# A change to a kernel

A Trainium2 kernel in raw Bass. Each change is traced through the code before it is run; then its result is given, and at the end why.

## The inputs

From the reference program:

~~~python
kernel_name = 'mk_early_fusion_embed_d1_tok_img768_r4_3b362c'
~~~

The reference program's inputs, by name, type and shape:

~~~text
x: float32 [8, 3, 128, 128]
x_txt: int32 [8, 128]
itok_BS_0_4999: int32 [8, 128]
mask_BS_i0_1: int32 [8, 128]
pos_BS: int32 [8, 128]
L0_tok_patch_w: float32 [192, 3, 16, 16]
L0_tok_patch_b: float32 [192]
L0_tok_ln_g: float32 [192]
L0_tok_ln_b: float32 [192]
L0_tok_qkv_w: float32 [192, 576]
L0_tok_qkv_b: float32 [576]
L0_tok_proj_w: float32 [192, 192]
L0_tok_proj_b: float32 [192]
L0_tok_ff1_w: float32 [192, 768]
L0_tok_ff1_b: float32 [768]
L0_tok_ff2_w: float32 [768, 192]
L0_tok_ff2_b: float32 [192]
L0_txt_word_table: float32 [30522, 192]
L0_txt_domain_table: float32 [1250, 128]
L0_txt_pos_table: float32 [128, 192]
L0_txt_type_table: float32 [2, 192]
L0_txt_proj_w: float32 [192, 128]
L0_txt_proj_b: float32 [192]
L0_txt_ln_gamma: float32 [192]
L0_txt_ln_beta: float32 [192]
L0_attn_ln1_g: float32 [192]
L0_attn_ln1_b: float32 [192]
L0_attn_attn_qkv_w: float32 [192, 576]
L0_attn_attn_qkv_b: float32 [576]
L0_attn_attn_proj_w: float32 [192, 192]
L0_attn_attn_proj_b: float32 [192]
L0_attn_ssm_qkv_w: float32 [192, 576]
L0_attn_ssm_qkv_b: float32 [576]
L0_attn_ssm_out_w: float32 [192, 192]
L0_attn_ssm_out_b: float32 [192]
L0_attn_ssm_ln_g: float32 [192]
L0_attn_ssm_ln_b: float32 [192]
L0_attn_out_w: float32 [192, 192]
L0_attn_out_b: float32 [192]
L0_attn_mlp_w1: float32 [192, 768]
L0_attn_mlp_b1: float32 [768]
L0_attn_mlp_w2: float32 [768, 192]
L0_attn_mlp_b2: float32 [192]
L0_attn_lnm_g: float32 [192]
L0_attn_lnm_b: float32 [192]
L0_ffn_gate_w: float32 [16, 192]
L0_ffn_shared_wg: float32 [2, 192, 768]
L0_ffn_shared_wu: float32 [2, 192, 768]
L0_ffn_shared_wd: float32 [2, 768, 192]
L0_ffn_wg: float32 [16, 192, 768]
L0_ffn_wu: float32 [16, 192, 768]
L0_ffn_wd: float32 [16, 768, 192]
~~~

## The kernel

This version passes the check below. Parts that the changes do not touch are left out, as marked.

~~~python
import numpy as np
import concourse.bass as bass
from concourse import mybir
from contextlib import ExitStack
F32 = mybir.dt.float32
I32 = mybir.dt.int32
U32 = mybir.dt.uint32
ALU = mybir.AluOpType
ACT = mybir.ActivationFunctionType
AX = mybir.AxisListType
B = 8
IMG = 64
TXT = 128
L = IMG + TXT
D = 192
# ... lines 16 to 21 stand in the diff
HG = NH // 4
NI = B * IMG
IT = NI // 128
PAIRS = B // 2
PT = 2 * L
TP = PT // 128
NT = PAIRS * TP
NTOK = B * L
E_R, E_S = 16, 2
NE = E_R + E_S
TOPK = 2
RF = TOPK * NTOK // 128
RP = E_R // 2
RT = RF + RP
RR = RP
FR = RF // RR
RK = FR + 1
SLOTS = RF + 2 * RP
HALF = 64
NEG = -10000.0
WINDOW = 64
CH = L // 3
# ... lines 44 to 68 left out
for _name, _n in [("patch_b", D), ("out_b", D)]:
# ... lines 70 to 72 left out
def build(nc, a, out):
    ctx = ExitStack()
    with ctx:
        def sb(name, shape, dt=F32):
            return ctx.enter_context(nc.sbuf_tensor(name, shape, dt))
        def sem(name):
            return ctx.enter_context(nc.semaphore(name))
        ident = sb("ident", [128, 128])
        ones = sb("ones", [1, 512])
# ... lines 82 to 92 left out
        w_rdn2 = sb("w_rdn2", [128, FM, D])
        w_so = sb("w_so", [128, 3, D])
        w_out = sb("w_out", [128, 3, D])
        w_pt = sb("w_pt", [128, 2, D])
        w_po = sb("w_po", [128, 3, D])
        b_v = sb("b_v", [128, 2 * D])
        b_so = sb("b_so", [128, D])
        b_m2 = sb("b_m2", [128, D])
        parity = sb("parity", [128, 4])
        q_be = sb("q_be", [128, 3])
        phi_b = sb("phi_b", [128, 6])
        const_b = sb("const_b", [128, 2])
        const_all = sb("const_all", [128, 2, 128])
        const = sb("const", [128, D])
        eps_sum = sb("eps_sum", [128, 24])
        w_m2 = sb("w_m2", [128, FM, D])
        w_gate = sb("w_gate", [128, 2, E_R])
        minus_half = sb("minus_half", [128, 4])
        zeros = sb("zeros", [128, D])
        carrier = sb("carrier", [128, 1])
        carrier_p = sb("carrier_p", [128, 1])
        carrier_a = sb("carrier_a", [128, 16])
# ... lines 115 to 120 stand in the diff
        ones_sq = sb("ones_sq", [128, 128])
        steps = sb("steps", [128, 2 * NT])
        slot_no = sb("slot_no", [1, SLOTS])
        st = sb("st", [128, TP, 6])
        st_in = sb("st_in", [128, IT + B, 6])
        mv_in = sb("mv_in", [128, IT + B, 2])
        ve_in = sb("ve_in", [128, IT + B])
        rs_in = sb("rs_in", [128, IT + B])
        mv = sb("mv", [128, 4, 2])
        ve = sb("ve", [128, 4])
        rs = sb("rs", [128, 4])
        PS = ctx.enter_context(nc.psum_tensor("PS", [128, 8, 512], F32))
        ld_const = sem("ld_const")
        ld_patch = sem("ld_patch")
        ld_tok = sem("ld_tok")
        ld_txt = sem("ld_txt")
        ld_attn = sem("ld_attn")
        ld_moe = sem("ld_moe")
        ld_idx = sem("ld_idx")
        gathered = [sem(f"gathered{b}") for b in range(4)]
# ... lines 141 to 146 stand in the diff
            p_ve1 p_rs1 p_x p_ve2 p_rs2 p_z p_zT p_xn
            pj_mm q_even q_odd k_out phi_r phi_e phi_c phi_s phi v_mm v_out vi_copy su_mm v_row vi_row
            s_mm l_mm ab_read max_out exp_out pT_mm pT_out pv_mm lo_mm o_soft o_lin oT_mm
            aT_mm aT_out set_b fold_mm fold_a fold_v pool_step
            so_mm so_read c_ve1 c_rs1 c_z1 z1_mm z1_out out_mm x2_read c_ve2 c_rs2 c_z2 z2_mm z2_out
            up_mm up_out dn_mm c_hx h2_read c_ve3 c_rs3 c_x3 c_x3T c_x3s c_lg c_ls c_ex
            d_m d_cnt d_slot zeroed scattered
            e_up e_sg e_gu e_dn e_acc o_done
            r_w0 r_w1 r_w2 r_w3 r_d0 r_d1 r_d2 r_d3 r_hT r_ht r_x0 r_x1 r_xT r_xe r_g r_sg r_u r_h r_y r_ye r_st0 r_st1""".split()
        S = {n: sem(n) for n in names}
        scr = ExitStack()
        def tb(name, shape, dt=F32):
            return scr.enter_context(nc.sbuf_tensor(name, shape, dt))
        w_tff1 = tb("w_tff1", [128, 3, 3, 128])
        w_tff2 = tb("w_tff2", [128, FM, D])
        w_tproj = tb("w_tproj", [128, 3, 128])
        b_ff2 = tb("b_ff2", [128, D])
        h1T = tb("h1T", [128, FM, NI])
        xT = tb("xT", [128, 2, NI])
        y1T = tb("y1T", [128, 2, NI])
        words = tb("words", [128, B, D])
        aTA = tb("aTA", [128, 2, NI])
        ptA = tb("ptA", [128, HP, 128])
        w_patch = tb("w_patch", [128, FM, D])
        patches = tb("patches", [128, FM, NI])
        place = tb("place", [128, B * TXT], I32)
        place_hot = tb("place_hot", [128, B, TXT])
        kind = tb("kind", [2, B * TXT], I32)
        kind_hot = tb("kind_hot", [2, B, TXT])
        dom = tb("dom", [128, B, 128])
        w_txt = tb("w_txt", [128, D])
        w_pos = tb("w_pos", [128, D])
        w_kind = tb("w_kind", [2, D])
        b_kind = tb("b_kind", [2, D])
        domT = tb("domT", [128, B, 128])
# ... lines 182 to 189 left out
        zA = tb("zA", [128, IT, D])
        oA = tb("oA", [128, IT, D])
# ... lines 192 to 201 left out
        w_sgu = sb("w_sgu", [128, E_S, 3, FF])
# ... lines 203 to 233 left out
        before = tb3("before", [128, NT, E_R])
# ... lines 235 to 270 left out
        def row(name, n=D):
            return rows[0:1, ROWS[name]:ROWS[name] + n]
# ... lines 273 to 279 left out
        def normal_at(t):
            p, k = divmod(t, TP)
            return p if k == 0 else IT + 2 * p + k - 1
        def head_rows(g, r, linear):
            first = (32 * (r // 2) if not linear else 64 + 32 * (r // 2)) if g == 2 else 64 * g + 32 * (r // 2)
            return slice(first, first + 32), 2 if g == 2 else (1 if linear else 0)
# ... lines 286 to 305 left out
        def slots_of(r, k):
            first = [r * FR + k] if k < FR else [r * 2 + RF, r * 2 + (RF + 1)]
            return [slice(i, i + 1) if isinstance(i, int) else bass.ds(i, 1) for i in first]
# ... lines 309 to 319 left out
        def _(sp):
            for dst, name in ((w_patch, "w_patch"), (patches, "patches")):
                sp.dma_start(dst[:, :, :], a[name]).then_inc(ld_patch, 16)
            for dst, name in ((ident, "ident"), (cols, "cols"), (rows, "rows")):
                sp.dma_start(dst[:, :], a[name]).then_inc(ld_const, 16)
            sp.dma_start(place[:, :], a["place"].broadcast_to([128, B * TXT])).then_inc(ld_txt, 16)
            sp.dma_start(kind[:, :], a["kind"].broadcast_to([2, B * TXT])).then_inc(ld_txt, 16)
            for dst, name in ((w_txt, "w_txt"), (w_pos, "w_pos"), (w_kind, "w_kind"), (b_kind, "b_kind"), (gam_txt, "gam_txt"), (bet_txt, "bet_txt")):
                sp.dma_start(dst[:, :], a[name]).then_inc(ld_txt, 16)
            sp.dma_start(w_tff1[:, :, :, :], a["w_tff1"]).then_inc(ld_tok, 16)
            sp.dma_start(w_tqk[:, :, :, :], a["w_tqk"]).then_inc(ld_tok, 16)
            for dst, name in ((pe_tab, "pe_tab"), (w_tff2, "w_tff2"), (w_tv, "w_tv"), (w_tproj, "w_tproj")):
                sp.dma_start(dst[:, :, :], a[name]).then_inc(ld_tok, 16)
            sp.dma_start(b_ff2[:, :], a["b_ff2"]).then_inc(ld_tok, 16)
            for dst, name in ((w_qk, "w_qk"), (w_m1, "w_m1")):
                sp.dma_start(dst[:, :, :, :], a[name]).then_inc(ld_attn, 16)
            for dst, name in ((w_v, "w_v"), (w_so, "w_so"), (w_out, "w_out"), (w_pt, "w_pt"),
                              (w_m2, "w_m2"), (w_gate, "w_gate"), (rank, "rank")):
                sp.dma_start(dst[:, :, :], a[name]).then_inc(ld_attn, 16)
            for dst, name in ((causal, "causal"), (keep, "keep"), (parity, "parity"), (b_v, "b_v"), (b_so, "b_so"), (b_m2, "b_m2")):
                sp.dma_start(dst[:, :], a[name]).then_inc(ld_attn, 16)
            for dst, name in ((earlier, "earlier"), (steps, "steps"), (slot_no, "slot_no")):
                sp.dma_start(dst[:, :], a[name]).then_inc(ld_moe, 16)
            sp.wait_ge(S["p_zT"], 4)
            for e in range(E_S):
                sp.dma_start(w_sgu[:, e, :, :], a["shared_gu"][e]).then_inc(ld_moe, 16)
                sp.dma_start(w_sdn[:, e, :, :], a["shared_wd"][e]).then_inc(ld_moe, 16)
# ... lines 347 to 352 stand in the diff
                    sp.dma_start(gate_up(k, h), a["wgu"][bass.ds(e, 1)].rearrange("o p c n -> p (o c) n")).then_inc(S[f"r_w{k}"], 16)
            sp.wait_ge(S["d_slot"], 2)
            for k in range(FR):
                load_weights(0, k)
            sp.wait_ge(S["scattered"], 16 * TOPK * NT)
            def load(i, n, j, r, k):
                static = isinstance(i, int)
                if not static or i >= 2:
                    sp.wait_ge(S["r_xT"], i - 1)
                sp.dma_start(xs[:, j:j + 1, :], x_tiles[rows_of(r, k)].rearrange("o p d -> p o d")).then_inc(S[f"r_x{j}"], 16)
                if static and i == 1:
                    sp.wait_ge(S["e_dn"], 4 * EARLY)
                    load_weights(0, FR)
                if not static or i >= FR and i + 1 < RT:
                    sp.wait_ge(S["r_u"], i - 2)
                    load_weights(r + (k + 1) // RK, (k + 1) % RK)
            in_order(sp, load)
            for i in range(NT):
                sp.wait_ge(S["o_done"], i + 1)
                p, t = divmod(i, TP)
                if t == 0:
                    for k in range(2):
                        sp.dma_start(out[2 * p + k, 0:IMG, :], acc[IMG * k:IMG * k + IMG, i, :]).then_inc(stored, 16)
                else:
                    sp.dma_start(out[2 * p + t - 1, IMG:L, :], acc[:, i, :]).then_inc(stored, 16)
            sp.wait_ge(stored, 16 * 2 * B)
        @block.gpsimd
        def _(pool):
            pool.dma_start(ids[:, :, :], a["ids"]).then_inc(ld_idx, 16)
            pool.memset(ones[:, :], 1.0).then_inc(set_up, 1)
# ... lines 383 to 394 left out
            for i in range(IT):
# ... lines 396 to 398 left out
            def text_gain(b):
# ... lines 400 to 402 left out
                pool.tensor_tensor(h_sb[:, IT + b, :], words[:, b, :], bet_txt[:, :], ALU.add).then_inc(S["h_txt"], 1)
# ... lines 404 to 415 left out
            for y, eps in enumerate((0.0, 1e-4)):
# ... lines 417 to 422 left out
            norm_power(0, 1, slice(IT, IT + B))
            norm_power(0, 2, slice(IT, IT + B))
            for i in range(IT + 1):
                if i < IT:
# ... lines 427 to 433 left out
            def phi(p, k):
                at = 4 * p + k + 1
                chunk = 1 + k // 2
                half = slice(0, 128) if k < 2 else slice(DR, 128)
# ... lines 438 to 463 left out
            for q in range(PAIRS + 1):
# ... lines 465 to 477 left out
                if q == 0:
                    pool.wait_ge(S["p_z"], B + IT)
# ... lines 480 to 487 left out
                else:
# ... lines 489 to 491 left out
                    pool.tensor_tensor(hx[:, 1:TP, :], h_sb[:, IT + 2 * p:IT + 2 * p + 2, :], res[:, 1:TP, :], ALU.add
# ... lines 493 to 522 left out
        def _(act):
# ... lines 524 to 526 left out
            for k in range(2):
                act.wait_ge(S["t_dT"], k + 1)
                act.activation(domT[:, 4 * k:4 * k + 4, :], PS[:, 6 + k, :].rearrange("p (b t) -> p b t", b=4), ACT.Copy).then_inc(S["t_dc"], 1)
# ... lines 530 to 537 left out
            act.activation(y1T[:, 1, :], PS[:, 5, :], ACT.Identity, bias=col("tok_ff2_b", 1)).then_inc(S["a_y"], 1)
# ... lines 539 to 550 left out
            for i in range(IT):
# ... lines 552 to 560 left out
            outputs_out(IT - 1)
            act.activation(carrier_a[:, 15:16], minus_half[:, 0:1], ACT.Gelu_apprx_tanh)
            def text_out(n):
                act.wait_ge(S["p_zT"], n + 1)
                for c in range(2):
                    seqs = X[:, c, :].rearrange("p (b s) -> p b s", s=L)
# ... lines 567 to 569 left out
            def images_out(i, n, banks):
                act.wait_ge(S["p_zT"], 2 + min(i, 1) + 1)
                for c in range(2):
                    seqs = X[:, c, :].rearrange("p (b s) -> p b s", s=L)
# ... lines 574 to 594 left out
            def project_out(p, k, banks):
# ... lines 596 to 603 left out
                else:
                    keys_out(2, b, slice(0, DR))
                    even_queries(p, 2, a, slice(0, DR))
                    exponents(p, 2, a, slice(DR, 128))
                    exponents(p, 3, b, slice(DR, 128))
# ... lines 609 to 613 left out
            def weights(u, hh):
# ... lines 615 to 617 left out
                for t, at in enumerate((slice(0, 128), slice(128, 256), slice(256, SQ + 1))):
# ... lines 619 to 625 left out
            def attention_out(p):
# ... lines 627 to 632 left out
                act.activation(mix[DR:128, :], flat[DR:128, 3 * PT:4 * PT], ACT.Copy).then_inc(S["aT_out"], 1)
            def linear_turned(p):
                act.wait_ge(S["z1_mm"], p + 1)
                act.activation(zX[:, 1, :], PS[:, 7, 0:PT], ACT.Copy).then_inc(S["z1_out"], 1)
                act.activation(mix[0:DR, :], PS[0:DR, 6, 0:PT], ACT.Copy).then_inc(S["z1_out"], 1)
# ... lines 638 to 648 left out
            def inputs_turned(p):
                act.wait_ge(S["c_x3T"], p + 1)
                act.activation(X[:, :, PT * p:PT * p + PT], PS[:, 6:8, 0:PT], ACT.Copy).then_inc(S["c_x3s"], 1)
            def step(q, j):
# ... lines 653 to 656 left out
                if j == 1 and q == 0:
                    act.wait_ge(S["fold_mm"], 2)
                    act.activation(w_po[:, 0, :], PS[:, 5, 0:D], ACT.Copy).then_inc(S["fold_a"], 1)
                    act.activation(w_po[DR:128, 2, :], PS[DR:128, 6, 0:D], ACT.Copy).then_inc(S["fold_a"], 1)
# ... lines 661 to 698 left out
            def silu(first, last):
                for n in range(first, last + 1):
# ... lines 701 to 704 left out
            def silu_loop(first, rounds):
                with act.Fori(0, rounds) as r:
                    for k in range(2):
                        act.wait_ge(S["e_up"], r * 2 + (first + k + 1))
                        act.wait_ge(S["e_gu"], r * 2 + (first + k - 1))
                        act.activation(sg[:, (first + k) % 2, :], PS[:, (first + k) % 2, :], ACT.Silu).then_inc(S["e_sg"], 1)
# ... lines 711 to 746 left out
            def load_down(r, k):
                for h, at in enumerate(slots_of(r, k)):
# ... lines 749 to 768 left out
        def _(dve):
# ... lines 770 to 784 left out
            for i in range(IT):
                dve.wait_ge(S["patch_mm"], i + 1)
                statistics(PS[:, i, 0:D], i, 1e-5, st[:, 0, :], mv, ve).then_inc(S["a_ve"], 1)
            for i in range(IT):
# ... lines 789 to 796 left out
            dve.tensor_scalar(place_hot[:, :, :].rearrange("p b t -> p (b t)"), place[:, :], col("iota"), None, ALU.is_equal)
            dve.tensor_scalar(kind_hot[:, :, :].rearrange("p b t -> p (b t)"), kind[:, :], col("kind", 0, 2), None, ALU.is_equal)
            dve.tensor_tensor(w_kind[:, :], w_kind[:, :], b_kind[:, :], ALU.add).then_inc(S["t_hot"], 1)
            dve.wait_ge(S["a_zT"], IT)
# ... lines 801 to 824 left out
            dve.tensor_scalar(y1T[:, 0, :], PS[:, 4, :], col("tok_ff2_b", 0), None, ALU.add).then_inc(S["a_y"], 1)
# ... lines 826 to 833 left out
            def less_maximum(i):
                dve.wait_ge(S["a_s"], i + 1)
                sc = PS[:, 0:4, 0:HG * IMG].rearrange("p r (g k) -> p r g k", k=IMG)
                link(dve.reduce_max(mxA[:, :].rearrange("p (r g) -> p r g", r=4), sc, AX.X))
# ... lines 838 to 842 left out
            def tile_of(t):
                return TP * t if t < IT else TP * ((t - IT) // 2) + 1 + (t - IT) % 2
            def z_in(t):
                return zA[:, t, :] if t < IT else words[:, t - IT, :]
# ... lines 847 to 864 left out
            text_tiles = range(IT, IT + B)
# ... lines 866 to 871 left out
            for i in range(IT):
                if i + 1 < IT:
# ... lines 874 to 893 left out
            for c in range(2):
                dve.wait_ge(S["a_pj"], c + 1)
                dve.scalar_tensor_tensor(y1T[:, c, :], PS[:, 2 + c, :], pb2[:, c:c + 1], xT[:, c, :],
# ... lines 897 to 912 left out
            dve.tensor_scalar(w_po[0:DR, 2, :], w_out[0:DR, 2, :], col("ssm_ln_g", 0, DR), None, ALU.mult).then_inc(S["set_b"], 1)
# ... lines 914 to 924 left out
            for i in range(IT + 2):
                if i < IT:
                    image_sum(i)
                if 1 <= i <= IT:
# ... lines 929 to 941 left out
            def project_out(p, k, banks):
# ... lines 943 to 950 left out
                else:
                    odd_queries(2, a, slice(0, DR))
                    phi_linear(p, 2, a, slice(DR, 128))
                    dve.wait_ge(S["pj_mm"], 6 * p + 2 * k + 2)
                    phi_linear(p, 3, b, slice(DR, 128))
# ... lines 956 to 1017 left out
            def step(q, j):
                u, p = UNITS * q + j, q - 1
                if q < PAIRS:
# ... lines 1021 to 1027 left out
                    dve.reduce_max(nm[:, :, 0:2], sm[:, :, 0:256].rearrange("p h (t k) -> p h t k", t=2), AX.X, negate=True)
                    dve.reduce_max(nm[:, :, 2:3], sm[:, :, 256:SQ + 1].rearrange("p h (t k) -> p h t k", t=1), AX.X, negate=True
# ... lines 1030 to 1087 left out
            def gate_times_up(first, last):
                for n in range(first, last + 1):
# ... lines 1090 to 1124 left out
            link(dve.reduce_max(r1[:, 0, :], logits, AX.X))
# ... lines 1126 to 1128 left out
            link(dve.reduce_sum(r1[:, 1, :], lg[:, :, :], AX.X))
            link(dve.reciprocal(r1[:, 1, :], r1[:, 1, :]))
            link(dve.tensor_tensor(lg[:, :, :], lg[:, :, :], over(r1[:, 1, :]), ALU.mult))
            for k in range(TOPK):
                top, first, hot = r1[:, 2 + k, :], r1[:, 0, :], chosen[:, k, :, :]
                link(dve.reduce_max(top, lg[:, :, :], AX.X))
                link(dve.tensor_tensor(hot, lg[:, :, :], over(top), ALU.is_equal))
                link(dve.tensor_tensor(hot, hot, rank[:, :, :], ALU.mult))
                link(dve.reduce_max(first, hot, AX.X))
                link(dve.tensor_tensor(hot, rank[:, :, :], over(first), ALU.is_equal))
                gate_times_up(10 + k, 10 + k)
                if k == 0:
                    link(dve.scalar_tensor_tensor(lg[:, :, :], hot, -2.0, lg[:, :, :], ALU.mult, ALU.add))
# ... lines 1142 to 1161 left out
            link(dve.reduce_sum(tiles_of[:, :, :].rearrange("p k e -> p e k"), beyond[:, :, :].rearrange("p e (k n) -> p e k n", k=2), AX.X))
# ... lines 1163 to 1179 left out
            for k in range(TOPK):
                link(dve.tensor_tensor(pick[:, :, :], at_slot[:, :, :], chosen[:, k, :, :], ALU.mult))
                link(dve.reduce_sum(slot_f[:, k, :], pick[:, :, :], AX.X))
# ... lines 1183 to 1186 left out
            link(dve.reduce_sum(expert_f[:, 0, :], passed[:, :, :], AX.X))
# ... lines 1188 to 1217 left out
            add_routed(0, "o_done")
            add_shared(EARLY, range(4))
            gate_times_up(n + 6, n + 7)
            add_routed(1, "o_done")
            gate_times_up(n + 8, n + 10)
            dve.wait_ge(S["e_acc"], 4 * EARLY + 4)
            add_routed(2)
            gate_times_up(n + 11, n + 11)
            add_shared(EARLY + 1, range(4), "o_done")
        @block.tensor
        def _(pe):
            def accumulate(dst, pairs):
                for k, (lhs, rhs) in enumerate(pairs):
                    mm = pe.matmul(dst, lhs, rhs, start=(k == 0), stop=(k == len(pairs) - 1))
                return mm
            def turn_split(low, high, src):
                pe.transpose(low, src[:, 0:DM], ident[:, :])
                return pe.transpose(high, src[:, DR:D], ident[:, :])
            pe.wait_ge(set_up, 3)
            for _ in range(WARM):
                pe.matmul(PS[:, 7, 0:D], ones_sq[:, :], zeros[:, :], start=True, stop=True)
# ... lines 1239 to 1246 stand in the diff
                    mm = pe.transpose(PS[:, 6 + k, 128 * b:128 * b + 128], dom[:, 4 * k + b, :], ident[:, :])
                mm.then_inc(S["t_dT"], 1)
            for i in range(IT):
                pe.wait_ge(S["a_z"], i + 1)
                at = slice(128 * i, 128 * i + 128)
                turn_split(PS[:, 4, at], PS[:, 5, at], zA[:, i, :]).then_inc(S["a_zT"], 1)
            def text_terms(k):
                if k < 2:
                    pe.wait_ge(S["t_dc"], k + 1)
                    pe.wait_ge(S["t_hot"], 1)
# ... lines 1257 to 1265 stand in the diff
                pe.matmul(PS[:, b, :], w[:, k, 1, :], x[:, 1, :], start=True, stop=False, skip_group_check=True)
                pe.matmul(PS[:, a, :], w[DR:128, k, 2, :], x[DR:128, 1, :], start=False, stop=True, skip_group_check=True
                          ).then_inc(S[done], 1)
                pe.matmul(PS[:, b, :], w[0:DR, k, 2, :], x[0:DR, 0, :], start=False, stop=True, skip_group_check=True
                          ).then_inc(S[done], 1)
            def tok_up(src, base, bank0):
                for k in range(3):
                    if k == 2:
                        pe.wait_ge(S["a_h"], base + 2)
                    in_pairs(w_tff1, k, src, bank0 + 2 * k % 4, bank0 + 2 * k % 4 + 1, "a_ff1")
            text_terms(0)
            pe.wait_ge(ld_tok, 7 * 16)
            pe.wait_ge(S["a_x"], 2)
            tok_up(xT, 0, 0)
            for m in range(FM):
                pe.wait_ge(S["a_h"], m + 1)
                for c in range(2):
                    mm = pe.matmul(PS[:, 4 + c, :], w_tff2[:, m, DR * c:DR * c + 128], h1T[:, m, :], start=(m == 0), stop=(m == FM - 1),
                                   skip_group_check=True)
                    if m == FM - 1:
                        mm.then_inc(S["a_ff2"], 1)
            text_terms(1)
            pe.wait_ge(S["a_y"], 2)
            for g in range(HG):
# ... lines 1290 to 1292 left out
                in_pairs(w_tqk, g, y1T, (2 * g) % 4, (2 * g) % 4 + 1, "a_mm")
# ... lines 1294 to 1296 left out
            for c, rows_c in enumerate(REST):
                pe.matmul(PS[:, 4 + c, VB0:VB0 + 1], w_tproj[rows_c, 2, :],
                          cols[rows_c, COLS["tok_v_b"] + 1 - c:COLS["tok_v_b"] + 2 - c],
                          start=False, stop=True, skip_group_check=True).then_inc(S["a_pb"], 1)
            for k in range(2):
                for w in range(4 * k, 4 * k + 4):
                    for half in range(2):
                        pe.matmul(PS[64 * half:64 * half + 64, 4 + k, 96 * (w % 4):96 * (w % 4) + 96], y1T[:, 0, IMG * w:IMG * w + IMG],
                                  w_tv[:, 0, 96 * half:96 * half + 96], start=(w % 4 == 0), stop=False, skip_group_check=True)
            for k in range(2):
                for w in range(4 * k, 4 * k + 4):
                    for half in range(2):
                        mm = pe.matmul(PS[64 * half:64 * half + 64, 4 + k, 96 * (w % 4):96 * (w % 4) + 96],
                                       y1T[DR:128, 1, IMG * w:IMG * w + IMG], w_tv[DR:128, 1, 96 * half:96 * half + 96],
# ... lines 1311 to 1333 left out
            for i in range(IT):
                if i + 1 < IT:
# ... lines 1336 to 1339 left out
                for k in range(HP):
                    mm = pe.transpose(PS[:, 4 + k // 4, 128 * (k % 4):128 * (k % 4) + 128],
                                      pA[:, i % 2, 2 * k:2 * k + 2, :].rearrange("p h k -> p (h k)"), ident[:, :])
# ... lines 1343 to 1356 left out
            img_turn_outputs(IT - 1)
            pe.wait_ge(S["a_at"], IT)
            for c in range(2):
                pe.matmul(PS[:, 2 + c, :], w_tproj[:, c, :], aTA[:, c, :], start=True, stop=False, skip_group_check=True)
            for c, rows_c in enumerate(REST):
                pe.matmul(PS[:, 2 + c, :], w_tproj[rows_c, 2, :], aTA[rows_c, 1 - c, :], start=False, stop=True, skip_group_check=True
                          ).then_inc(S["a_pj"], 1)
            def turn_text(n):
                pe.wait_ge(S["p_z"], 4 * n + 4)
                if n >= 1:
                    pe.wait_ge(S["p_xn"], n)
                for b in range(4 * n, 4 * n + 4):
                    at = slice(128 * (b % 4), 128 * (b % 4) + 128)
                    mm = turn_split(PS[:, 0, at], PS[:, 1, at], words[:, b, :])
                mm.then_inc(S["p_zT"], 1)
            pe.wait_ge(S["a_x1"], 2)
            tok_up(y1T, FM, 2)
            turn_text(0)
            for i in range(IT):
                if i >= 2:
                    pe.wait_ge(S["h_img"], i - 1)
                at = slice(128 * i, 128 * i + 128)
                for m in range(FM):
                    if i == 0:
# ... lines 1381 to 1387 stand in the diff
            def turn_images(first, last, banks):
                for i in range(first, last + 1):
                    pe.wait_ge(S["p_z"], B + i + 1)
                    at = slice(128 * (i - first), 128 * (i - first) + 128)
                    mm = turn_split(PS[:, banks[0], at], PS[:, banks[1], at], zA[:, i, :])
                mm.then_inc(S["p_zT"], 1)
            pe.wait_ge(S["p_xn"], 2)
            turn_images(0, 0, (0, 1))
            def project(p, k, banks):
                at = slice(PT * p, PT * p + PT)
                a, b = banks
                pe.matmul(PS[:, a, 0:PT], w_qk[:, k, 0, :], X[:, 0, at], start=True, stop=False, skip_group_check=True)
                pe.matmul(PS[:, b, 0:PT], w_qk[:, k, 1, :], X[:, 1, at], start=True, stop=False, skip_group_check=True)
                pe.matmul(PS[:, a, 0:PT], w_qk[DR:128, k, 2, :], X[DR:128, 1, at], start=False, stop=True, skip_group_check=True
                          ).then_inc(S["pj_mm"], 1)
                pe.matmul(PS[:, b, 0:PT], w_qk[0:DR, k, 2, :], X[0:DR, 0, at], start=False, stop=True, skip_group_check=True
                          ).then_inc(S["pj_mm"], 1)
            def project_values(p, s, banks):
                a, b = banks
                first = PT * p + L * s
                head, tail = slice(first, first + 128), slice(first + CH, first + L)
                pe.matmul(PS[:, a, 0:2 * D], X[:, 0, head], w_v[:, 0, :], start=True, stop=False, skip_group_check=True)
                pe.matmul(PS[:, b, 0:2 * D], X[:, 1, tail], w_v[:, 1, :], start=True, stop=False, skip_group_check=True)
                pe.matmul(PS[:, a, 0:2 * D], X[DR:128, 1, head], w_v[DR:128, 2, :], start=False, stop=True, skip_group_check=True
                          ).then_inc(S["v_mm"], 1)
                pe.matmul(PS[:, b, 0:2 * D], X[0:DR, 0, tail], w_v[0:DR, 2, :], start=False, stop=True, skip_group_check=True
# ... lines 1414 to 1424 left out
            def scores(q, j):
                g, odd = divmod(j, 2)
                first = PT * q
# ... lines 1428 to 1441 left out
            def linear_scores(q, j):
                g, s = divmod(j, 2)
                first = L * s
                for r in (0, 2, 1, 3):
                    rows, chunk = head_rows(g, r, True)
                    pe.matmul(PS[:, r // 2, L * (r % 2):L * (r % 2) + 128], km[rows, chunk, first:first + 128],
                              qm[rows, r % 2, chunk, first + CH:first + L], start=True, stop=True)
                for c in (0, 2):
                    for r in (0, 2, 1, 3):
                        rows, chunk = head_rows(g, r, True)
                        at = slice(first + CH * c, first + CH * c + CH)
# ... lines 1453 to 1455 left out
            def turn_weights(u, hh):
# ... lines 1457 to 1459 left out
                for t in range(TP):
                    at = slice(128 * t, 128 * t + 128)
                    mm = pe.transpose(PS[:, 2, at], pb[:, u % 2, hh, at], ident[:, :])
                mm.then_inc(S["pT_mm"], 1)
            def soft_values(u):
# ... lines 1465 to 1472 left out
                for s in range(2):
                    for c, kind in enumerate((VA, VT)):
# ... lines 1475 to 1504 left out
            def turn_heads(G):
# ... lines 1506 to 1508 left out
                for k in range(6):
                    mm = pe.transpose(PS[:, k // 4, 128 * (k % 4):128 * (k % 4) + 128], o_raw[:, k // 3, 128 * (k % 3):128 * (k % 3) + 128],
                                      ident[:, :])
                mm.then_inc(S["oT_mm"], 1)
            def turn_attention(p):
                for n, y in enumerate((1, 0)):
                    for c in range(2):
                        for t in range(TP):
                            k = 6 * n + 3 * c + t
                            mm = pe.transpose(PS[:, 5 + k // 4, 128 * (k % 4):128 * (k % 4) + 128], oN[:, 3 * y + t, CH * c:CH * c + 128],
                                              ident[:, :])
# ... lines 1520 to 1522 left out
            def state_out(p):
# ... lines 1524 to 1526 left out
                for t in range(TP):
                    rows = (slice(DR, 128), slice(0, DR))[t % 2]
# ... lines 1529 to 1531 left out
            def merge(p):
                for t in range(TP):
                    at = slice(128 * t, 128 * t + 128)
                    mm = accumulate(PS[:, 5 + t, 0:D], [(half_of(aoX[:, 0, :], 0, t), w_po[:, 0, :]), (zX[:, 1, at], w_po[:, 1, :]),
# ... lines 1536 to 1544 left out
            def widen(p):
                pe.wait_ge(S["z2_out"], 2 * p + 2)
                for k in range(3):
# ... lines 1548 to 1554 left out
                    pe.matmul(PS[:, a, 0:PT], w_m1[DR:128, k, 2, :], zX[DR:128, 1, :], start=False, stop=True, skip_group_check=True
                              ).then_inc(S["up_mm"], 1)
                    pe.matmul(PS[:, b, 0:PT], w_m1[0:DR, k, 2, :], zX[0:DR, 0, :], start=False, stop=True, skip_group_check=True
                              ).then_inc(S["up_mm"], 1)
            def narrow(p):
                pe.wait_ge(S["up_out"], p * FM + FM)
                for t in range(TP):
                    accumulate(PS[:, DOWN_BANKS[t], 0:D], [(hT[:, m, 128 * t:128 * t + 128], w_m2[:, m, :]) for m in range(FM)]
                               ).then_inc(S["dn_mm"], 1)
            def fold():
                pe.wait_ge(S["set_b"], 2)
                for n, (bank, lo, k) in enumerate(((5, 0, slice(0, 128)), (6, DR, slice(128, D)))):
                    pe.matmul(PS[lo:128, bank, 0:D], w_pt[:, 0, k], w_out[:, 0, :], start=True, stop=False, skip_group_check=True)
                    pe.matmul(PS[lo:128, bank, 0:D], w_pt[DR:128, 1, k], w_out[DR:128, 2, :], start=False, stop=True,
                              skip_group_check=True).then_inc(S["fold_mm"], 1)
                pe.matmul(PS[:, 7, 0:D], const_all[:, 0, :], w_out[:, 0, :], start=True, stop=False, skip_group_check=True)
                pe.matmul(PS[:, 7, 0:D], const_all[DR:128, 1, :], w_out[DR:128, 2, :], start=False, stop=False, skip_group_check=True)
                pe.matmul(PS[:, 7, 0:D], ones[:, 0:128], row("out_b"), start=False, stop=True, skip_group_check=True
                          ).then_inc(S["fold_mm"], 1)
            def first_filler(q, j):
                p = q - 1
                if j == 0 and q < PAIRS:
                    if q == 0:
                        pe.wait_ge(S["k_out"], 1)
                    else:
# ... lines 1580 to 1583 left out
                        else:
                            pe.wait_ge(S["c_x3s"], q - 1)
                    sum_values(q)
                elif j == 1:
# ... lines 1588 to 1591 left out
                    else:
                        pe.wait_ge(S["c_x3s"], p)
# ... lines 1594 to 1686 left out
                    soft_values(u - 1)
                third_filler(q, j)
                G = 3 * q + j // 2 - 1
                if j % 2 == 0 and 0 <= G < GROUPS:
                    turn_heads(G)
            pe.wait_ge(set_up, 6)
            pe.wait_ge(ld_attn, 15 * 16)
            pe.wait_ge(S["p_xn"], 3)
            project(0, 0, (5, 6))
            project(0, 1, (3, 4))
            turn_images(1, 3, (2, 7))
            project_values(0, 0, (0, 1))
            pe.wait_ge(S["p_xn"], 4)
            project_values(0, 1, (2, 7))
            pe.wait_ge(S["v_out"], 4)
            pe.wait_ge(S["phi_e"], 2)
            pe.wait_ge(S["phi_r"], 2)
            for q in range(PAIRS):
                for j in range(UNITS):
                    step(q, j)
            def up_units(first, last):
# ... lines 1708 to 1721 stand in the diff
                for t in tiles:
                    if k >= 1 and t % 2 == 0:
                        pe.wait_ge(S["e_acc"], 4 * (k - 1) + t + 2)
                    for m in range(FM):
                        if t == 0:
                            pe.wait_ge(S["e_gu"], FM * k + m + 1)
                        mm = pe.matmul(PS[:, 5 - t // 2, D * (t % 2):D * (t % 2) + D], gu[:, k % 2, m, 128 * t:128 * t + 128],
# ... lines 1729 to 1738 stand in the diff
            turn_weights(u, 0)
            turn_weights(u, 1)
            soft_values(u)
            turn_heads(GROUPS - 1)
            pe.wait_ge(S["c_x3s"], p)
            pe.wait_ge(S["ab_read"], TURN["o", GROUPS - 1] + 1)
            turn_attention(p)
            pe.wait_ge(ld_moe, 16 * (3 + 2 * E_S))
            up_units(0, 0)
            pe.wait_ge(S["aT_out"], 3 * p + 3)
            state_out(p)
            up_units(1, 2)
            turn_tiles(in_z, "c_z1", p, "z1_mm")
            up_units(3, 3)
            pe.wait_ge(S["z1_out"], 2 * p + 2)
            merge(p)
            up_units(4, 5)
            turn_tiles(in_z, "c_z2", p, "z2_mm")
            up_units(6, 6)
            widen(p)
            logits(0, TP * p - 1)
# ... lines 1760 to 1763 left out
            pe.wait_ge(S["c_x3s"], PAIRS)
# ... lines 1765 to 1768 left out
            for k, w in enumerate((earlier, ones_sq)):
# ... lines 1770 to 1781 left out
            def down(i, j, r, k):
                pe.wait_ge(S[f"r_d{k}"], r * 16 + 16 if k < FR else r * 32 + 32)
                if k < FR:
                    pe.wait_ge(S["r_h"], i + 1)
                    pe.wait_ge(S["r_ye"], i + 1)
                    accumulate(PS[:, 4 + j, 0:D], [(rh[:, j, 128 * m:128 * m + 128], down_weights(k)[:, m, :]) for m in range(FM)]
# ... lines 1788 to 1796 left out
            def turn_hidden(i, j, r):
                pe.wait_ge(S["r_h"], i + 1)
                pe.wait_ge(S["r_ye"], i + 1)
                for m in range(FM):
                    dst = PS[:, 6 + j, 128 * m:128 * m + 128] if m < 4 else PS[:, 4 + j, 128 * (m - 4):128 * (m - 4) + 128]
                    mm = pe.transpose(dst, rh[:, j, 128 * m:128 * m + 128], ident[:, :])
                mm.then_inc(S["r_hT"], 1)
            turn_tokens(0, 0)
            def whole_tile(i, j, k, between):
# ... lines 1806 to 1808 left out
                for y, read in enumerate(("r_sg", "r_h")):
# ... lines 1810 to 1816 left out
                for m in range(FM):
                    for y, done in enumerate(("r_g", "r_u")):
                        mm = pe.matmul(dst(y, m), w[REST[y], 2, 128 * m:128 * m + 128], xt[REST[y], j, 1 - y, :], start=False,
# ... lines 1820 to 1822 left out
            def half_tiles(i, j, k):
                parts = ((0, slice(0, 512)), (1, slice(512, FF)))
                for y, read in enumerate(("r_sg", "r_h")):
# ... lines 1826 to 1830 left out
                for y, done in enumerate(("r_g", "r_u")):
                    for bank, at in parts:
                        for h in range(2):
                            mm = pe.matmul(PS[HALF * h:HALF * h + HALF, 2 * y + bank, 0:at.stop - at.start],
                                           xt[REST[y], j, 1 - y, HALF * h:HALF * h + HALF], gate_up(k, h)[REST[y], 2, at], start=False, stop=True,
# ... lines 1836 to 1862 left out
def layout(i):
    f = np.float32
    def chunks(w, p):
        return np.ascontiguousarray(w.reshape(-1, p, w.shape[-1]).transpose(1, 0, 2))
# ... lines 1867 to 1872 left out
    def halves(w):
        return np.ascontiguousarray(np.stack([w[0:DM], w[DR:], np.concatenate([w[0:DR], w[DM:]], 0)], 1))
    def pairs(w):
        return np.ascontiguousarray(np.stack([np.stack([w[0:DM, 2 * k], w[DR:, 2 * k + 1],
                                                        np.concatenate([w[0:DR, 2 * k + 1], w[DM:, 2 * k]], 0)], 1)
                                              for k in range(w.shape[1] // 2)], 1))
    def shared_rows(v):
        return np.ascontiguousarray(np.broadcast_to(v, (128, v.size)))
    def both(v):
        return np.stack([v[0:DM], v[DR:]], 1)
# ... lines 1883 to 1888 left out
    a["patches"] = chunks(x, 128)
    a["w_patch"] = chunks(i["L0_tok_patch_w"].reshape(D, FF).T, 128)
# ... lines 1891 to 1893 left out
    a["w_tqk"] = pairs(np.stack([spread(tqkv[:, 0:D]), spread(tqkv[:, D:2 * D])], 2).reshape(D, 2 * HG, 128))
    a["w_tv"] = np.ascontiguousarray(both(turned(tqkv[:, 2 * D:])))
    proj = np.ascontiguousarray(turned(i["L0_tok_proj_w"].T).T)
    a["w_tproj"] = np.ascontiguousarray(pairs(np.stack([proj[:, 0:DM], proj[:, DR:]], 1))[:, 0])
    a["b_ff2"] = shared_rows(i["L0_tok_ff2_b"])
    a["place"], a["kind"] = (np.ascontiguousarray(i[n].reshape(1, -1)) for n in ("pos_BS", "mask_BS_i0_1"))
    a["w_pos"] = i["L0_txt_pos_table"]
    a["w_kind"] = i["L0_txt_type_table"]
    a["b_kind"] = np.ascontiguousarray(np.broadcast_to(i["L0_txt_proj_b"], (2, D)))
    a["w_txt"] = np.ascontiguousarray(i["L0_txt_proj_w"].T)
    a["gam_txt"] = np.ascontiguousarray(np.broadcast_to(i["L0_txt_ln_gamma"], (128, D)))
    a["bet_txt"] = np.ascontiguousarray(np.broadcast_to(i["L0_txt_ln_beta"], (128, D)))
# ... lines 1906 to 1909 left out
    a["w_qk"] = pairs(np.stack([q[:, 0:DM], k[:, 0:DM], q2[:, 0:DM], k2[:, 0:DM], np.concatenate([q[:, DM:], q2[:, DM:]], 1),
                                np.concatenate([k[:, DM:], k2[:, DM:]], 1)], 1))
    a["w_v"] = halves(np.concatenate([w1[:, 2 * D:], w2[:, 2 * D:]], 1))
    a["w_so"], a["w_out"] = halves(i["L0_attn_ssm_out_w"]), halves(i["L0_attn_out_w"])
    a["w_pt"] = np.ascontiguousarray(halves(np.ascontiguousarray(i["L0_attn_attn_proj_w"].T))[:, 0:3:2])
    a["w_m1"] = pairs(i["L0_attn_mlp_w1"].reshape(D, FM, 128))
    a["w_m2"] = chunks(i["L0_attn_mlp_w2"], 128)
    a["b_v"] = shared_rows(np.concatenate([b1[2 * D:], b2[2 * D:]]))
    a["b_so"], a["b_m2"] = shared_rows(i["L0_attn_ssm_out_b"]), shared_rows(i["L0_attn_mlp_b2"])
    gate = i["L0_ffn_gate_w"].T
    a["w_gate"] = np.ascontiguousarray(np.stack([gate[0:DM], gate[DR:]], 1))
    v = {"tok_ff1_b": (i["L0_tok_ff1_b"], 128), "tok_q_b": (spread(tb[0:D]).reshape(-1), 128),
         "tok_k_b": (spread(tb[D:2 * D]).reshape(-1), 128), "mlp_b1": (i["L0_attn_mlp_b1"], 128)}
    v = {n: vec(*x) for n, x in v.items()}
    for n in ("ln_g", "ln_b", "ff2_b", "proj_b"):
        v["tok_" + n] = both(i["L0_tok_" + n])
    v["tok_v_b"] = both(turned(tb[2 * D:]))
    v["iota"], v["kind"] = np.arange(128, dtype=f)[:, None], np.arange(128, dtype=f)[:, None]
    for n in ("ln1_g", "ln1_b", "attn_proj_b", "ssm_ln_g", "ssm_ln_b", "lnm_g", "lnm_b"):
        v[n] = both(i["L0_attn_" + n])
    for n, k in (("q_b", 0), ("k_b", 1)):
        x, y = b1[k * D:k * D + D], b2[k * D:k * D + D]
        v[n] = np.stack([x[0:DM], y[0:DM], np.concatenate([x[DM:], y[DM:]])], 1)
    a["cols"] = np.ascontiguousarray(np.concatenate([v[n] for n in COLS], 1))
    r = {"patch_b": i["L0_tok_patch_b"], "out_b": i["L0_attn_out_b"]}
# ... lines 1935 to 1943 stand in the diff
    a["earlier"] = np.triu(np.ones((128, 128), f), 1)
    steps = np.arange(NT, dtype=f) * f(128)
    a["steps"] = np.ascontiguousarray(np.broadcast_to(np.concatenate([steps, steps + f(HALF)]), (128, 2 * NT)))
    even = (np.arange(128) // DH % 2 == 0).astype(f)
    a["parity"] = np.ascontiguousarray(np.stack([even * f(DH ** -0.5), (1 - even) * f(DH ** -0.5), even, 1 - even], 1))
    a["slot_no"] = np.concatenate([np.arange(RF, dtype=f) * f(128), f(128 * RF) + np.arange(2 * RP, dtype=f) * f(HALF)])[None]
    q, k = np.arange(128)[:, None] % CH, np.arange(128)[None]
    near = (k <= q + WINDOW) & (k > q)
    a["keep"] = np.concatenate([near, near, k[:, 0:CH] <= q], 1).astype(np.int32)
    q, k = np.arange(128)[None] + CH, np.arange(128)[:, None]
    past = [k <= q, k % CH <= np.arange(CH)[None]]
    a["causal"] = np.where(np.concatenate(past, 1), f(DH ** -0.5), f(0))
    a["rank"] = np.ascontiguousarray(np.broadcast_to(np.arange(E_R, 0, -1, dtype=f), (128, NT, E_R)))
    ang = np.arange(IMG, dtype=f)[:, None] / np.power(f(10000.0), f(2.0) * np.arange(D // 2, dtype=f)[None] / f(D))
    pe = np.zeros((IMG, D), f)
    pe[:, 0::2], pe[:, 1::2] = np.sin(ang), np.cos(ang)
    a["pe_tab"] = np.ascontiguousarray(np.stack([pe.T[0:DM], pe.T[DR:]], 1))
    return a
def kernel(**inputs):
    import concourse.bacc as bacc
    from concourse.bass_utils import run_bass_kernel_spmd
# ... lines 1965 to 1972 left out
~~~

## The check

Each version is built for the chip and then run in the instruction-level simulator with its race detector on. The run must end, and the outputs must be finite and agree with the reference within bounds. A version can fail by a data race, a semaphore race, a deadlock, NaN or inf, wrong values, a read of memory that it has not written, or a refusal by the build. The simulator fills memory that was never written with NaN and refuses most reads of bytes that still belong to an earlier tile.

## Change 1, to the kernel above

~~~diff
--- before.py
+++ after.py
@@ -16,6 +16,7 @@
 DM = 128
 DR = D - DM
 REST = (slice(DR, DM), slice(0, DR))
+LOW, HIGH = slice(0, DR), slice(DR, DM)
 FF = 768
 FM = FF // 128
 NH, DH = 12, 16
@@ -115,6 +116,7 @@
         h_sb = sb("h_sb", [128, IT + B, D])
         acc = sb("acc", [128, NT, D])
         X = sb("X", [128, 2, NTOK])
+        X2 = sb("X2", [128, NTOK])
         chosen = sb("chosen", [128, TOPK, NT, E_R])
         weight = sb("weight", [128, TOPK, NT])
         earlier = sb("earlier", [128, 128])
@@ -141,6 +143,7 @@
         set_up = sem("set_up")
         vs = sem("dve_step")
         stored = sem("stored")
+        shifted = sem("shifted")
         names = """patch_mm a_ve a_rs a_z a_zT a_x a_ff1 a_h a_ff2 a_y a_mm a_q a_k a_vmm a_v a_pb a_s a_sub a_exp
             a_pT a_ptc a_o a_on a_oT a_at a_pj a_x1 a_hmm h_img
             t_hot t_dT t_dc t_pm t_rd t_ve t_rs t_z t_g h_txt
@@ -347,6 +350,11 @@
             sp.wait_ge(set_up, 3)
             sp.dma_start(x_slots.rearrange("(i p) d -> p i d", p=128),
                          zeros[:, :].rearrange("p (o d) -> p o d", o=1).broadcast_to([128, RT, D])).then_inc(S["zeroed"], 16)
+            for p in range(PAIRS):
+                at = slice(PT * p, PT * p + PT)
+                sp.wait_ge(S["c_x3s"], p + 1)
+                sp.dma_start(X2[LOW, at], X[HIGH, 1, at]).then_inc(shifted, 16)
+                sp.dma_start(X2[HIGH, at], X[LOW, 0, at]).then_inc(shifted, 16)
             def load_weights(r, k):
                 for h, at in enumerate(slots_of(r, k)):
                     e = sp.value_load(expert[0:1, at], min_val=0, max_val=E_R - 1)
@@ -1239,8 +1247,12 @@
             pe.wait_ge(ld_patch, 32)
             pe.wait_ge(ld_const, 48)
             for i in range(IT):
-                accumulate(PS[:, i, 0:D], [(patches[:, j, 128 * i:128 * i + 128], w_patch[:, j, :]) for j in range(FM)]
-                           + [(ones[:, 0:128], row("patch_b"))]).then_inc(S["patch_mm"], 1)
+                pe.matmul(PS[:, i, 0:D], ones[:, 0:128], row("patch_b"), start=True, stop=False, skip_group_check=True)
+            for i in range(IT):
+                for j in range(FM):
+                    mm = pe.matmul(PS[:, i, 0:D], patches[:, j, 128 * i:128 * i + 128], w_patch[:, j, :], start=False, stop=(j == FM - 1),
+                                   skip_group_check=True)
+                mm.then_inc(S["patch_mm"], 1)
             for k in range(2):
                 pe.wait_ge(gathered[k], 64)
                 for b in range(4):
@@ -1257,9 +1269,10 @@
                     pe.wait_ge(ld_txt, 8 * 16)
                 else:
                     pe.wait_ge(S["t_rd"], 2 * k - 2)
-                for b in (2 * k, 2 * k + 1):
-                    mm = accumulate(PS[:, 6 + k % 2, D * (b % 2):D * (b % 2) + D],
-                                    [(domT[:, b, :], w_txt[:, :]), (place_hot[:, b, :], w_pos[:, :]), (kind_hot[:, b, :], w_kind[:, :])])
+                for n, (hot, w) in enumerate(((domT, w_txt), (place_hot, w_pos), (kind_hot, w_kind))):
+                    for b in (2 * k, 2 * k + 1):
+                        mm = pe.matmul(PS[:, 6 + k % 2, D * (b % 2):D * (b % 2) + D], hot[:, b, :], w[:, :], start=(n == 0 and b % 2 == 0),
+                                       stop=(n == 2), skip_group_check=True)
                 mm.then_inc(S["t_pm"], 1)
             def in_pairs(w, k, x, a, b, done):
                 pe.matmul(PS[:, a, :], w[:, k, 0, :], x[:, 0, :], start=True, stop=False, skip_group_check=True)
@@ -1381,7 +1394,7 @@
                         pe.wait_ge(S["a_h"], FM + m + 1)
                     pe.matmul(PS[:, 6 + i % 2, 0:D], h1T[:, m, at], w_tff2[:, m, :], start=(m == 0), stop=False, skip_group_check=True)
                 pe.matmul(PS[:, 6 + i % 2, 0:128], y1T[:, 0, at], ident[:, :], start=False, stop=False, skip_group_check=True)
-                pe.matmul(PS[:, 6 + i % 2, 128:D], y1T[DR:128, 1, at], ident[DR:128, DR:128], start=False, stop=True, skip_group_check=True
+                pe.matmul(PS[:, 6 + i % 2, 128:D], y1T[:, 1, at], ident[:, DR:128], start=False, stop=True, skip_group_check=True
                           ).then_inc(S["a_hmm"], 1)
                 if i == 1:
                     turn_text(1)
@@ -1708,14 +1721,15 @@
                 for n in range(first, last + 1):
                     k, m = divmod(n, FM)
                     e, s = CHUNKS[k]
-                    x = X[:, :, 512 * s:512 * s + 512]
+                    at, cols_m = slice(512 * s, 512 * s + 512), slice(128 * m, 128 * m + 128)
+                    if m == 0:
+                        pe.wait_ge(shifted, 32 * ((512 * s + 511) // PT + 1))
                     if n >= 2:
                         pe.wait_ge(S["e_gu"], n - 1)
-                    cols_m = slice(128 * m, 128 * m + 128)
-                    for c in range(2):
-                        pe.matmul(PS[:, 2 * c + n % 2, :], w_sgu[:, e, c, cols_m], x[:, c, :], start=True, stop=False)
-                    for c in range(2):
-                        mm = pe.matmul(PS[:, 2 * c + n % 2, :], w_sgu[REST[c], e, 2, cols_m], x[REST[c], 1 - c, :], start=False, stop=True)
+                    for c, x in enumerate((X[:, 0, at], X[:, 1, at], X2[:, at])):
+                        for y, rows_y in enumerate((LOW, HIGH)):
+                            mm = pe.matmul(PS[:, 2 * y + n % 2, :], w_sgu[rows_y, e, c, cols_m], x[rows_y, :], start=(c == 0), stop=(c == 2),
+                                           skip_group_check=True)
                     mm.then_inc(S["e_up"], 1)
             def down_tiles(k, tiles):
                 e = CHUNKS[k][0]
@@ -1729,10 +1743,10 @@
                                        w_sdn[:, e, m, :], start=(m == 0), stop=(m == FM - 1))
                     mm.then_inc(S["e_dn"], 1)
             def logits(first, last):
-                for t in range(first, last + 1):
-                    mm = accumulate(PS[:, 4, E_R * t:E_R * t + E_R],
-                                    [(X[:, 0, 128 * t:128 * t + 128], w_gate[:, 0, :]),
-                                     (X[DR:DM, 1, 128 * t:128 * t + 128], w_gate[DR:DM, 1, :])])
+                for n, rows_c in enumerate((slice(0, DM), HIGH)):
+                    for t in range(first, last + 1):
+                        mm = pe.matmul(PS[:, 4, E_R * t:E_R * t + E_R], X[rows_c, n, 128 * t:128 * t + 128], w_gate[rows_c, n, :],
+                                       start=(n == 0 and t == 0), stop=(n == 1), skip_group_check=True)
                 return mm
             p, u = PAIRS - 1, UNITS * PAIRS - 1
             linear_values(u)
@@ -1935,9 +1949,10 @@
     a["rows"] = np.concatenate([r[n] for n in ROWS])[None]
     a["word_table"], a["domain_table"] = i["L0_txt_word_table"], i["L0_txt_domain_table"]
     a["ids"] = np.ascontiguousarray(np.stack([i["itok_BS_0_4999"].T, i["x_txt"].T], 1))
-    for n, g, u in (("wgu", "wg", "wu"), ("shared_gu", "shared_wg", "shared_wu")):
-        g, u = i["L0_ffn_" + g], i["L0_ffn_" + u]
-        a[n] = np.ascontiguousarray(np.stack([g[:, 0:DM], u[:, DR:], np.concatenate([u[:, 0:DR], g[:, DM:]], 1)], 2))
+    g, u = ([i["L0_ffn_shared_" + n][:, DR * c:DR * c + DR] for c in range(3)] for n in ("wg", "wu"))
+    a["shared_gu"] = np.ascontiguousarray(np.stack([np.concatenate([g[c], u[(c + 1) % 3]], 1) for c in range(3)], 2))
+    g, u = i["L0_ffn_wg"], i["L0_ffn_wu"]
+    a["wgu"] = np.ascontiguousarray(np.stack([g[:, 0:DM], u[:, DR:], np.concatenate([u[:, 0:DR], g[:, DM:]], 1)], 2))
     for n in ("wd", "shared_wd"):
         a[n] = np.ascontiguousarray(i["L0_ffn_" + n].reshape(-1, FM, 128, D).transpose(0, 2, 1, 3))
     a["ident"] = np.eye(128, dtype=f)
~~~

### Trace

1. The hunks, in order.
 - Constants `LOW` = rows 0:64 and `HIGH` = rows 64:128 are added.
 - `X2` [128, 1536] fp32 is added: 6144 bytes per partition.
 - Semaphore `shifted` is added.
 - SP gains four trips, each a wait on `c_x3s` and two SBUF copies from X to X2, with 16 on `shifted` per copy.
 - Patch matmuls: the bias goes first, banks 0 to 3.
 - `text_terms`: order and start flags change, banks 6 and 7.
 - Image residual: the second operand grows from 64 to 128 rows.
 - `up_units`: three half-row pairs from X and X2, banks 0 to 3, with a new wait on `shifted`.
 - `logits`: order and start flags change, bank 4.
 - `layout`: `shared_gu` is repacked; `wgu` keeps its formula.

2. Constants and space. DM=128, D=192, DR=64, so the slices are complementary halves. X2 has its own name. The left-out allocations prevent forming a total, so 6 KiB of growth cannot be judged further.

3. SP order. The new trips follow the zeroing DMA and precede `sp.wait_ge(S["d_slot"], 2)`. Could the wait for `c_x3s` 4 hold back something needed to reach 4? The shared weights are issued earlier, after `p_zT` 4. What SP issues afterwards is routed expert weights, gathered tiles and outputs, and the routing needs logits that follow `pe.wait_ge(S["c_x3s"], PAIRS)`. No cycle appears. PE's early up-projection needs `shifted` only for earlier pairs, if its chunk is s=0 or 1: (511)//384+1=2 pairs, (1023)//384+1=3 pairs. With s=2 it would need 4 pairs, but before the last turn the old code could not have used that chunk's X either.

4. The copies' data. ACT writes `X[:, :, PT*p:PT*p+PT]` in one activation and increments `c_x3s`; SP waits p+1 before reading. For p=0 the columns are 0:384, for p=2 768:1152, for p=3 1152:1536, so X2 is filled completely. Both sides are SBUF, partitions only in dim 0, 64 rows, fp32: legal for a plain DMA.

5. Patch group. Bank i gets one K=1 matmul with start=True, which clears the bank and overwrites columns 0:192, then six accumulating ones, j=0..5, stop at j=5. `patch_mm` rises once per i as before. `ones` and `rows` are covered by `set_up` 3 and `ld_const` 48 (three DMAs). Banks 0 to 3 are separate, so interleaving groups is harmless. It closes.

6. Text terms. For k, b=2k starts with True at columns 0:192 and clears the whole bank's bits. Then b=2k+1 at 192:384 with start=False finds clear bits and overwrites. The n=1 and n=2 matmuls add to both. The Trainium skill's PSUM page states this idiom: `first_mm` only on the first matmul issued in a bank, with disjoint columns. `mm` is the last matmul, so `t_pm` still rises after both groups. Closed.

7. Image residual. `y1T[:, 1, at]` against `ident[:, 64:128]` gives output column j = y1T[64+j]; the extra rows 0:64 meet zeros. Those rows are written by `act.activation(y1T[:, 1, :], ...)` and later by the `scalar_tensor_tensor` for c=1, both over all partitions, so they are finite. Closed.

8. Shared weights against X. X chunk 0 holds dims 0:128, chunk 1 holds 64:192. c=0: LOW is dims 0:64 with g[0], HIGH 64:128 with u[1]. c=1: LOW 64:128 with g[1], HIGH 128:192 with u[2]. c=2: X2 LOW is X[HIGH,1] = 128:192 with g[2], X2 HIGH is X[LOW,0] = 0:64 with u[0]. Each of gate and up gets all three blocks once. The stacked shape stays (E, 128, 3, FF).

9. Row tiles in `up_units`. LOW writes bank n%2, HIGH bank 2+n%2: n=0 uses 0 and 2, n=1 uses 1 and 3, n=6 uses 0 and 2. Do two row tiles meet in one bank? No: LOW never touches 2 or 3. Each bank starts at c=0 and stops at c=2. `mm` is the last, and matmuls complete in program order, so `e_up` covers both banks.

10. Logits. `logits(0, 8)` clears bank 4 at t=0 and overwrites columns of t=1..8 through clear bits; n=1 adds rows 64:128 of chunk 1, which are dims 128:192. A later call for t=9..11 has no start and needs clear bits in 144:192. Anything writing those columns from column 0 over 192 wide in between would also destroy the earlier logits. The lines between are left out; nothing printed breaks it.

11. `shifted` as a count. SP issues pair 0's two copies, waits `c_x3s` 2, issues pair 1's, waits 3, issues pair 2's, waits 4, issues pair 3's. It never waits for a copy to finish. All eight add 16 to one semaphore. Can PE's wait for pairs 0 and 1, value 64, be met by another pair's increments? Before `up_units(0, 0)` PE executes `pe.wait_ge(S["c_x3s"], p)` with p=3, so pair 2's X is already ready and SP may have issued pair 2's copies. Up to 96 increments can then be outstanding together.

12. Following it. With chunk 0 at s=0, `pe.wait_ge(shifted, 64)` can pass with, for example, 32 from pair 0, 16 from pair 1 and 16 from pair 2, leaving half of X2[:, 384:512] unwritten. The Trainium skill's DMA page says two DMAs in flight sharing one semaphore can fill each other's counts, that completion is not FIFO per issuing engine, and asks for one semaphore per in-flight slot. A shared SP queue therefore closes nothing.

13. Does another line order it? PE's `c_x3s` wait orders ACT, not the DMAs. Nothing makes pair 2's issue wait for pairs 0 and 1, or for PE's wait. `CHUNKS` is left out. If s=1 came first, value 96 would be waited while only three pairs could be issued, but the natural first chunk is s=0.

14. Forecast. The arithmetic, start flags, row tiles and operand legality hold. The one fault found is the partial count on `shifted`: increments of a later pair can satisfy a wait meant for earlier ones. The same gap leaves X2's write unordered with PE's read, but its direct form is a semaphore race. The left-out chunk order and the unformed space total keep some doubt.

Verdict before the run: it fails with a semaphore race (chance of passing: 17 in 100).

### Result

The version failed with a semaphore race.

~~~text
SemaphoreRace: PE (I-6258) waits for semaphore $114 shifted >= 64, which can be met by SP (I-98) (incremented it to 16), SP (I-99) (incremented it to 32), SP (I-101) (incremented it to 48), SP (I-102) (incremented it to 64) and also by SP (I-101) (incremented it to 48), SP (I-102) (incremented it to 64), SP (I-104) (incremented it to 80), SP (I-105) (incremented it to 96): on hardware the wait may pass after either.
~~~

## Trying a fix

Steps 11 and 12 found this fault. The counted I-98, I-99, I-101 and I-102 are pairs 0 and 1; I-104 and I-105, reaching 96, are pair 2's. PE's `shifted >= 64` needs pair 2 ordered behind the first four; SP's wait after each pair supplies that order.

~~~diff
--- before.py
+++ after.py
@@ -356,4 +356,5 @@
                 sp.dma_start(X2[LOW, at], X[HIGH, 1, at]).then_inc(shifted, 16)
                 sp.dma_start(X2[HIGH, at], X[LOW, 0, at]).then_inc(shifted, 16)
+                sp.wait_ge(shifted, 32 * p + 32)
             def load_weights(r, k):
                 for h, at in enumerate(slots_of(r, k)):
~~~

Each SP wait counts everything issued so far, so later increments follow the ones PE's 64, 96 or 128 counts. The copies need no further PE work once `c_x3s` permits them, so no cycle forms. No semaphore is added: 141 names follow `$114`, likely ending at 255, so four separate ones might not fit. The residual risk is a hidden fault in the left-out chunk order or in logits bank 4. Chance of passing: 88 in 100.

The patched version passed the check.

The pass confirms that the added waits remove the race and leave no deadlock in this build; the patched version was not run on a chip. It cures the fault, giving up the overlap of one pair's copies with the next. At most the waits after pairs 1 and 2 are needed, for the counts 64 and 96; PE waits for no count of 32, and nothing on `shifted` follows 128. "needs pair 2 ordered behind the first four" is too strong: ordering pair 2 after PE's wait would also do. The end at 255 was a guess, untested by the run.

## Why change 1 failed

The deciding rule is on the Trainium skill's DMA page: two DMAs in flight on one semaphore can fill each other's counts, and completion is not FIFO per issuing engine. Before the change `up_units` took its moving operand only from X, which ACT writes and `c_x3s` orders, so no DMA count stood between ACT's write and that read. The page reports stale reads on trn2. A chip could thus read stale X2; this kernel was not run on one.

The trace in hindsight. The forecast was right. Steps 11, 12 and 13 decided it, and they hold. Chunk order rested on the left-out `CHUNKS`; the printed 64 settles that an s=0 chunk is waited for, since s=1 gives 96 and s=2 gives 128. The patched version settles the open doubts on space (step 2), deadlock (step 3) and the logits columns (step 10) as far as the check goes. The consequence named in step 14, X2's writes unordered with PE's reads, is removed by the same added wait.

To carry over. When a change adds a series of DMAs on one semaphore and a consumer waits for a partial count, check that the uncounted DMAs are issued only after the counted ones have landed, or only after the consumer's wait; a wait on the source data's readiness does not by itself give either order.
